# Non-local attention, causal multi-head attention and a mixture-of-experts layer, four batches

A Trainium2 kernel in raw Bass, and a series of changes to it. Each change is traced through the code, then its result is given.

The kernel runs a convolutional non-local attention, a layer norm, causal four-head attention, a second layer norm and an eight-expert gated feed-forward layer with residuals. Every engine but Sync walks the same `schedule()`: batch `b` runs step `k` in slot `2*b + k`, and within a slot the batches come in ascending order. TensorE writes the PSUM banks `A`, `PR`, `Q` and `M`; ScalarE and VectorE read them into SBUF tensors, and GpSimd makes the diagonal matrices that carry the softmax maxima back into the score matmuls. Sync loads most inputs by DMA, ScalarE loads the constants and conv biases, and Sync stores the two output halves. All ordering between engines comes from counted semaphores, many of them raised once per batch.

## The inputs

The reference program's inputs, by name, type and shape:

~~~text
x: float32 [4, 64, 16, 16]
L0_conv_Wg: float32 [32, 64]
L0_conv_bg: float32 [32]
L0_conv_Wt: float32 [32, 64]
L0_conv_bt: float32 [32]
L0_conv_Wp: float32 [32, 64]
L0_conv_bp: float32 [32]
L0_conv_Wo: float32 [64, 32]
L0_conv_bo: float32 [64]
L1_attn_W_attn: float32 [64, 192]
L1_attn_W_proj: float32 [64, 64]
L1_ffn_Wr: float32 [64, 8]
L1_ffn_br: float32 [8]
L1_ffn_W1: float32 [8, 64, 64]
L1_ffn_b1: float32 [8, 64]
L1_ffn_g1: float32 [8, 64]
L1_ffn_be1: float32 [8, 64]
L1_ffn_m1: float32 [8, 64]
L1_ffn_v1: float32 [8, 64]
L1_ffn_W2: float32 [8, 64, 64]
L1_ffn_b2: float32 [8, 64]
L1_ffn_g2: float32 [8, 64]
L1_ffn_be2: float32 [8, 64]
L1_ffn_m2: float32 [8, 64]
L1_ffn_v2: float32 [8, 64]
L1_ffn_Wo: float32 [8, 64, 64]
L1_ffn_bo: float32 [8, 64]
~~~

## The kernel

This version passes the check below.

~~~python
from contextlib import ExitStack
import numpy as np
import concourse.bass as bass
from concourse import mybir
F32 = mybir.dt.float32
F32R = mybir.dt.float32r
BF16 = mybir.dt.bfloat16
ALU = mybir.AluOpType
ACT = mybir.ActivationFunctionType
X = mybir.AxisListType.X
P = 128
MASKED = -3.0e38
EPS_LN = 1e-5
EPS_BN = 1e-3
C_IDENT, C_CAUSAL, C_ROLES, C_END = 0, 128, 256, 260
ROLE_THETA, ROLE_PHI, ROLE_Q, ROLE_K = range(4)
def shape_constants():
    c = np.zeros((P, C_END), np.float32)
    p = np.arange(P)
    c[:, C_IDENT:C_IDENT + P] = np.eye(P)
    c[:, C_CAUSAL:C_CAUSAL + P] = np.where(p[None, :] > p[:, None], MASKED, 0.0)
    c[:, C_ROLES + ROLE_THETA] = -((p // 32) % 2)
    c[:, C_ROLES + ROLE_PHI] = -((p // 64) % 2)
    c[:, C_ROLES + ROLE_Q] = -((p // 16) % 2)
    c[:, C_ROLES + ROLE_K] = -((p // 32) % 2)
    return c
def conv_attention_moe(nc, a):
    B, C, H, W = a["x"].shape
    N = H * W
    CI = a["L0_conv_Wg"].shape[0]
    NB = N // P
    HEADS, HS = 4, C // 4
    E = a["L1_ffn_W1"].shape[0]
    PAIRS = E * C // P
    assert (B, C, N, CI, NB, E, PAIRS) == (4, 64, 256, 32, 2, 8, 4)
    SB = 2
    VW = HS + 1
    CX = 2 * C + 1
    with ExitStack() as ctx:
        def sb(name, shape, dt=F32):
            return ctx.enter_context(nc.sbuf_tensor(name, shape, dt))
        def ps(name, shape):
            return ctx.enter_context(nc.psum_tensor(name, shape, F32))
        def sem(name):
            return ctx.enter_context(nc.semaphore(name))
        const = sb("const", [P, C_END])
        ident = const[:, C_IDENT:C_IDENT + P]
        role = [const[:, C_ROLES + i:C_ROLES + i + 1] for i in range(4)]
        neg_ident = sb("neg_ident", [P, P])
        ident_bf = sb("ident_bf", [P, P], BF16)
        causal_bf = sb("causal_bf", [P, P], BF16)
        ones_r = sb("ones_r", [P, P], F32R)
        ones_f = sb("ones_f", [P, P])
        conv_w = sb("conv_w", [CI, 3, C + 1])
        conv_wo = sb("conv_wo", [C, CI])
        conv_woT = sb("conv_woT", [CI, C])
        conv_th4 = sb("conv_th4", [C + 1, 2, P])
        conv_vx = sb("conv_vx", [C + 1, CX])
        attn_w = sb("attn_w", [P, 3 * C])
        attn_qk = sb("attn_qk", [P, 2, HEADS, HS])
        attn_qk_hi = sb("attn_qk_hi", [P, 2, HEADS, 4, HS], F32R)
        attn_qk_lo = sb("attn_qk_lo", [P, 2, HEADS, 4, HS], F32R)
        attn_v_hi = sb("attn_v_hi", [P, C], F32R)
        attn_v_lo = sb("attn_v_lo", [P, C], F32R)
        attn_proj = sb("attn_proj", [C, C])
        w1 = sb("w1", [P, E, C])
        w1_hi = sb("w1_hi", [P, E * C], F32R)
        w1_lo = sb("w1_lo", [P, E * C], F32R)
        w2 = sb("w2", [P, PAIRS, P])
        w2s = sb("w2s", [P, PAIRS, P])
        wo = sb("wo", [P, PAIRS, C])
        bn_rows = sb("bn_rows", [2 * 5 * PAIRS, P])
        bn = sb("bn", [P, 2, 5, PAIRS])
        bn_var = sb("bn_var", [P, 2, PAIRS])
        bn_rs = sb("bn_rs", [P, 2, PAIRS])
        bn_s = sb("bn_s", [P, 2, PAIRS])
        bn_d = sb("bn_d", [P, 2, PAIRS])
        bn_ds = sb("bn_ds", [P, 2, PAIRS])
        bn_c = sb("bn_c", [P, 2, PAIRS])
        bn_nc = sb("bn_nc", [P, PAIRS])
        s2_diag = sb("s2_diag", [P, PAIRS, P])
        c2_blk = sb("c2_blk", [P, PAIRS * E])
        wr = sb("wr", [P, E])
        wr4 = sb("wr4", [P, E])
        br = sb("br", [1, E])
        bo = sb("bo", [E, C])
        cmat = sb("cmat", [E, C])
        pair_sel = sb("pair_sel", [E, E, C])
        half = sb("half", [P, 2 * PAIRS])
        def per_batch(name, shape, dt=F32):
            return [sb(f"{name}{b}", shape, dt) for b in range(B)]
        x1 = sb("x1", [C + 1, B, N])
        f_tmp = per_batch("f_tmp", [P, 2, N], F32R)
        th_s = per_batch("th_s", [P, N], F32R)
        ph_s = per_batch("ph_s", [P, N], F32R)
        vx = per_batch("vx", [P, NB, CX])
        m1 = per_batch("m1", [P, NB])
        diag1 = per_batch("diag1", [P, NB, P], F32R)
        p1 = per_batch("p1", [P, NB, N])
        r1 = per_batch("r1", [P, NB])
        t1 = per_batch("t1", [P, NB, C])
        t2 = per_batch("t2", [P, NB, C])
        ln = [dict(st=per_batch(f"ln{i}_st", [P, NB, 6]), mv=per_batch(f"ln{i}_mv", [P, NB, 2]),
                   var=per_batch(f"ln{i}_var", [P, NB]), rs=per_batch(f"ln{i}_rs", [P, NB]),
                   xh=per_batch(f"ln{i}_xh", [P, NB, C]), xs=per_batch(f"ln{i}_xs", [P, NB, 2, C]))
              for i in range(2)]
        xT = per_batch("xT", [P, N], F32R)
        x2T = sb("x2T", [P, B, N], F32R)
        qk_tmp = per_batch("qk_tmp", [P, 2, 2 * N], F32R)
        q_s = per_batch("q_s", [P, 2, N], F32R)
        k_s = per_batch("k_s", [P, 2, N], F32R)
        v2 = per_batch("v2", [P, NB, HEADS, VW])
        m2 = per_batch("m2", [P, NB, HEADS])
        diag2 = per_batch("diag2", [P, HEADS, NB, P], F32R)
        p2 = per_batch("p2", [P, 3, 512])
        r2 = per_batch("r2", [P, NB * HEADS])
        y2 = per_batch("y2", [P, NB, C])
        yT = per_batch("yT", [C, N])
        h1 = sb("h1", [P, PAIRS, B * N])
        xsum = [sb(f"xsum{i}", [P, N]) for i in range(B - 1)]
        gm = sb("gm", [P, NB])
        gl = sb("gl", [P, NB, E])
        ge = sb("ge", [P, NB, E])
        gs = sb("gs", [P, NB])
        gr = sb("gr", [P, NB])
        gw = sb("gw", [P, NB, E])
        gwT = sb("gwT", [E, N])
        w_b = sb("w_b", [P, PAIRS, N])
        cw = sb("cw", [C, N])
        h2 = [sb(f"h2_{i}", [P, SB, N]) for i in range(4)]
        o_sb = [sb(f"o_sb{i}", [C, SB, N]) for i in range(B // SB)]
        A = ps("A", [P, 3, 512])
        PR = [ps(f"PR{i}", [P, 512]) for i in range(2)]
        Q = [ps(f"Q{i}", [P, 512]) for i in range(2)]
        M = ps("M", [P, 512])
        pv1 = M[:, 0:NB * (C + 1)].rearrange("p (n c) -> p n c", n=NB)
        vps = M[:, 130:130 + NB * C]
        pv2 = M[:, 258:258 + NB * HEADS * VW].rearrange("p (n c) -> p n c", c=VW)
        x_in = [sem(f"x_in{b}") for b in range(B)]
        const_in, convw_in, attnw_in, bn_in, ffnw_in, out_done = map(
            sem, ("const_in", "convw_in", "attnw_in", "bn_in", "ffnw_in", "out_done"))
        x_ones = sem("x_ones")
        filled = sem("filled")
        v_const = sem("v_const")
        conv_T, woT_ok, vx_w, th4_ok, vxw_ok = map(sem, ("conv_T", "woT_ok", "vx_w", "th4_ok", "vxw_ok"))
        aw_scaled, aw_hi, aw_ok = map(sem, ("aw_scaled", "aw_hi", "aw_ok"))
        w1_rounded, w1_ok = sem("w1_rounded"), sem("w1_ok")
        bn_T, bn_ok, bn_step, bn_pow, s2d_ok, s2_b, w2s_ok = map(
            sem, ("bn_T", "bn_ok", "bn_step", "bn_pow", "s2d_ok", "s2_b", "w2s_ok"))
        c2_ok, cm_ps, cm_ok, wr_ok, sel_ok = map(sem, ("c2_ok", "cm_ps", "cm_ok", "wr_ok", "sel_ok"))
        f_ps, vx_ps, f_rnd, f_split, vx_ok = map(sem, ("f_ps", "vx_ps", "f_rnd", "f_split", "vx_ok"))
        s1_ps, m1_ok, d1_ok, s1t_ps, p1_ok, pv1_ps, r1_ok, t1_ok = map(
            sem, ("s1_ps", "m1_ok", "d1_ok", "s1t_ps", "p1_ok", "pv1_ps", "r1_ok", "t1_ok"))
        for i, l in enumerate(ln):
            for n in ("stats", "aggr", "eps", "pow", "xh", "hi", "xs", "T", "TT"):
                l["s_" + n] = sem(f"ln{i}_s_{n}")
        q_ps, k_ps, v_ps, q_rnd, k_rnd, q_ok, k_ok, v_ok = map(
            sem, ("q_ps", "k_ps", "v_ps", "q_rnd", "k_rnd", "q_ok", "k_ok", "v_ok"))
        s2a_ps, s2b_ps, m2_ok, d2_ok, s2t_ps, p2_ok = map(
            sem, ("s2a_ps", "s2b_ps", "m2_ok", "d2_ok", "s2t_ps", "p2_ok"))
        pv2_ps, r2_ok, y_ok, yT_ps, yT_ok, pj_ps, t2_ok = map(
            sem, ("pv2_ps", "r2_ok", "y_ok", "yT_ps", "yT_ok", "pj_ps", "t2_ok"))
        rows_done = sem("rows_done")
        l1_ps, h1_ok, xsum_ok = map(sem, ("l1_ps", "h1_ok", "xsum_ok"))
        g_ps, g_step, g_exp, g_ok, gT_ps, gT_ok, wb_ps, wb_ok, cw_ps, cw_ok = map(
            sem, ("g_ps", "g_step", "g_exp", "g_ok", "gT_ps", "gT_ok", "wb_ps", "wb_ok", "cw_ps", "cw_ok"))
        l2_ps, h2_ok, l3_step, l3_ps, o_ok = map(sem, ("l2_ps", "h2_ok", "l3_step", "l3_ps", "o_ok"))
        STEPS, LAG = 13, 2
        def schedule():
            for s in range(STEPS + LAG * (B - 1)):
                for b in range(B):
                    if 0 <= s - LAG * b < STEPS:
                        yield s - LAG * b, b
        N_CONVW, N_ATTNW, N_BN, N_FFNW = 8, 3, 10, 9
        block = ctx.enter_context(nc.Block())
        @block.sync
        def _(sp):
            def load(dst, src, s):
                sp.dma_start(dst, src).then_inc(s, 16)
            xv = a["x"].rearrange("b c h w -> b c (h w)")
            for i, n in enumerate(("t", "p", "g")):
                load(conv_w[:, i, 0:C], a[f"L0_conv_W{n}"], convw_in)
            load(conv_wo[:, :], a["L0_conv_Wo"], convw_in)
            load(x1[0:C, 0, :], xv[0], x_in[0])
            load(x1[0:C, 1, :], xv[1], x_in[1])
            load(attn_w[0:C, :], a["L1_attn_W_attn"], attnw_in)
            load(attn_w[C:P, :], a["L1_attn_W_attn"], attnw_in)
            load(x1[0:C, 2, :], xv[2], x_in[2])
            load(x1[0:C, 3, :], xv[3], x_in[3])
            load(attn_proj[:, :], a["L1_attn_W_proj"], attnw_in)
            for i in range(2):
                for j, n in enumerate(("g", "b", "m", "v", "be")):
                    r = (5 * i + j) * PAIRS
                    load(bn_rows[r:r + PAIRS, :],
                         a[f"L1_ffn_{n}{i + 1}"].rearrange("e h -> (e h)").rearrange("(q p) -> q p", p=P), bn_in)
            w1_v = a["L1_ffn_W1"].rearrange("e d h -> d e h")
            load(w1[0:C, :, :], w1_v, ffnw_in)
            load(w1[C:P, :, :], w1_v, ffnw_in)
            sp.wait_ge(filled, 1)
            w2_v = a["L1_ffn_W2"].rearrange("(q t) h k -> t h q k", t=2)
            for t in range(2):
                load(w2[C * t:C * t + C, :, C * t:C * t + C], w2_v[t], ffnw_in)
            load(wo[:, :, :], a["L1_ffn_Wo"].rearrange("e h d -> (e h) d").rearrange("(q p) d -> p q d", p=P), ffnw_in)
            load(wr[0:C, :], a["L1_ffn_Wr"], ffnw_in)
            load(wr[C:P, :], a["L1_ffn_Wr"], ffnw_in)
            load(br[:, :], a["L1_ffn_br"].rearrange("(a e) -> a e", a=1), ffnw_in)
            load(bo[:, :], a["L1_ffn_bo"], ffnw_in)
            ov = a["out"].rearrange("b c h w -> b c (h w)").rearrange("b c n -> c b n")
            for s in range(B // SB):
                sp.wait_ge(o_ok, s + 1)
                sp.dma_start(ov[:, SB * s:SB * s + SB, :], o_sb[s][:, :, :]).then_inc(out_done, 16)
            sp.wait_ge(out_done, 16 * (B // SB))
        @block.gpsimd
        def _(pool):
            pool.memset(w2[:, :, :], 0.0).then_inc(filled, 1)
            pool.memset(ones_f[:, :], 1.0).then_inc(filled, 1)
            pool.memset(half[:, :], -0.5).then_inc(filled, 1)
            pool.memset(c2_blk[:, :], 0.0).then_inc(filled, 1)
            for b in range(B):
                pool.memset(v2[b][:, :, :, :], 1.0).then_inc(filled, 1)
            def diagonal(out, m, batch_dims):
                n = m.shape[1]
                return pool.tensor_tensor(out, neg_ident[:, :].unsqueeze(1).to_broadcast([P, n, P]),
                                          m.unsqueeze(2).to_broadcast([P, n, P]), ALU.mult)
            def root(i, b):
                pool.wait_ge(ln[i]["s_eps"], b + 1)
                pool.tensor_tensor(ln[i]["rs"][b][:, :], ln[i]["var"][b][:, :], half[:, 0:NB],
                                   ALU.pow).then_inc(ln[i]["s_pow"], 1)
            for step, b in schedule():
                if step == 1:
                    if b == 0:
                        pool.wait_ge(v_const, 3)
                        pool.wait_ge(filled, 3)
                    pool.wait_ge(m1_ok, b + 1)
                    diagonal(diag1[b][:, :, :], m1[b][:, :], 1).then_inc(d1_ok, 1)
                if step == 3:
                    root(0, b)
                    if b == 0:
                        pool.wait_ge(bn_step, 1)
                        pool.tensor_tensor(bn_rs[:, :, :].rearrange("p a q -> p (a q)"),
                                           bn_var[:, :, :].rearrange("p a q -> p (a q)"), half[:, :],
                                           ALU.pow).then_inc(bn_pow, 1)
                        pool.wait_ge(bn_step, 3)
                        pool.tensor_tensor(s2_diag[:, :, :], ident.unsqueeze(1).to_broadcast([P, PAIRS, P]),
                                           bn_s[:, 1, :].unsqueeze(2).to_broadcast([P, PAIRS, P]),
                                           ALU.mult).then_inc(s2d_ok, 1)
                if step == 6:
                    for i in range(NB):
                        pool.wait_ge(m2_ok, NB * b + i + 1)
                        diagonal(diag2[b][:, :, i, :], m2[b][:, i, :], 1).then_inc(d2_ok, 1)
                if step == 10:
                    root(1, b)
                if step == 11 and b > 0:
                    pool.wait_ge(ln[1]["s_TT"], b + 1)
                    if b > 1:
                        pool.wait_ge(xsum_ok, b - 1)
                    first = (x2T[:, 0, :].bitcast(F32) if b == 1 else xsum[b - 2][:, :])
                    pool.tensor_tensor(xsum[b - 1][:, :], first, x2T[:, b, :].bitcast(F32),
                                       ALU.add).then_inc(xsum_ok, 1)
        @block.scalar
        def _(act):
            act.dma_start(const[:, :], a["constants"]).then_inc(const_in, 16)
            for i, n in enumerate(("t", "p", "g")):
                act.dma_start(conv_w[:, i, C:C + 1],
                              a[f"L0_conv_b{n}"].rearrange("(c a) -> c a", a=1)).then_inc(convw_in, 16)
            act.dma_start(conv_vx[C:C + 1, C + 1:CX],
                          a["L0_conv_bo"].rearrange("(a c) -> a c", a=1)).then_inc(convw_in, 16)
            def copy(out, in_):
                return act.activation(out, in_, ACT.Copy)
            act.wait_ge(conv_T, 1)
            copy(conv_th4[:, :, :], Q[0][0:C + 1, 0:2 * P].rearrange("c (t p) -> c t p", t=2)).then_inc(th4_ok, 1)
            act.wait_ge(vx_w, 1)
            copy(conv_vx[:, 0:C], Q[1][0:C + 1, C:2 * C]).then_inc(vxw_ok, 1)
            def xT_copy(i, b, out, bank):
                act.wait_ge(ln[i]["s_T"], b + 1)
                copy(out, bank[:, 0:N]).then_inc(ln[i]["s_TT"], 1)
            for step, b in schedule():
                if step == 0:
                    act.wait_ge(f_ps, b + 1)
                    copy(f_tmp[b][:, :, :], Q[b % 2][:, :].rearrange("p (t n) -> p t n", t=2)).then_inc(f_rnd, 1)
                    act.wait_ge(vx_ps, b + 1)
                    copy(vx[b][:, :, :], PR[0][:, 0:NB * CX].rearrange("p (n c) -> p n c", n=NB)).then_inc(vx_ok, 1)
                if step == 2:
                    act.wait_ge(s1t_ps, b + 1)
                    act.activation(p1[b][:, :, :], Q[b % 2][:, :].rearrange("p (n i) -> p n i", n=NB),
                                   ACT.Exp).then_inc(p1_ok, 1)
                    if b == 0:
                        act.wait_ge(bn_T, 1)
                        copy(bn[:, :, :, :], A[:, 0, 0:10 * PAIRS].rearrange("p (a v q) -> p a v q", a=2, v=5))\
                            .then_inc(bn_ok, 1)
                if step == 4:
                    xT_copy(0, b, xT[b][:, :], PR[1])
                    if b == 0:
                        act.wait_ge(cm_ps, 1)
                        copy(cmat[:, :], A[0:E, 2, 0:C]).then_inc(cm_ok, 1)
                if step == 5:
                    act.wait_ge(v_ps, b + 1)
                    act.wait_ge(filled, 5 + b)
                    copy(v2[b][:, :, :, 0:HS], vps.rearrange("p (n h d) -> p n h d", n=NB, h=HEADS)).then_inc(v_ok, 1)
                    act.wait_ge(q_ps, b + 1)
                    copy(qk_tmp[b][:, 0, :], PR[0][:, :]).then_inc(q_rnd, 1)
                    act.wait_ge(k_ps, b + 1)
                    copy(qk_tmp[b][:, 1, :], PR[1][:, :]).then_inc(k_rnd, 1)
                if step == 7:
                    act.wait_ge(s2t_ps, b + 1)
                    act.activation(p2[b][:, :, :], A[:, :, :], ACT.Exp).then_inc(p2_ok, 1)
                if step == 9:
                    act.wait_ge(yT_ps, b + 1)
                    copy(yT[b][:, :], Q[0][0:C, 0:N]).then_inc(yT_ok, 1)
                if step == 11:
                    xT_copy(1, b, x2T[:, b, :], Q[1])
                if step == 12 and b % SB == SB - 1:
                    s = b // SB
                    if s == 0:
                        act.wait_ge(bn_step, 6)
                    for q in range(PAIRS):
                        n = PAIRS * s + q
                        act.wait_ge(l1_ps, n + 1)
                        act.activation(h1[:, q, SB * N * s:SB * N * (s + 1)], PR[n % 2][:, :], ACT.Relu,
                                       bias=bn_c[:, 0, q:q + 1], scale=bn_s[:, 0, q:q + 1]).then_inc(h1_ok, 1)
            act.wait_ge(g_step, 2)
            act.activation(ge[:, :, :], gl[:, :, :], ACT.Exp).then_inc(g_exp, 1)
            act.wait_ge(gT_ps, 1)
            copy(gwT[:, :], M[0:E, N:2 * N]).then_inc(gT_ok, 1)
            for i in range(2):
                act.wait_ge(wb_ps, i + 1)
                copy(w_b[:, 2 * i:2 * i + 2, :], A[:, i, :].rearrange("p (q n) -> p q n", q=2)).then_inc(wb_ok, 1)
            act.wait_ge(cw_ps, 1)
            copy(cw[:, :], M[0:C, 0:N]).then_inc(cw_ok, 1)
        @block.vector
        def _(v):
            def mul_add(out, in0, scalar, in1):
                return v.scalar_tensor_tensor(out=out, in0=in0, scalar=scalar, in1=in1, op0=ALU.mult, op1=ALU.add)
            v.memset(x1[C:C + 1, :, :], 1.0).then_inc(x_ones, 1)
            v.memset(ones_r[:, :].bitcast(F32), 1.0).then_inc(v_const, 1)
            v.wait_ge(const_in, 16)
            v.tensor_copy(conv_vx[0:C, C + 1:CX], ident[0:C, 0:C]).then_inc(v_const, 1)
            v.tensor_scalar(neg_ident[:, :], ident, -1.0, None, ALU.mult).then_inc(v_const, 1)
            v.tensor_copy(conv_vx[:, C:C + 1], ident[0:C + 1, C:C + 1]).then_inc(v_const, 1)
            v.tensor_copy(ident_bf[:, :], ident).then_inc(v_const, 1)
            v.tensor_copy(causal_bf[:, :], const[:, C_CAUSAL:C_CAUSAL + P]).then_inc(v_const, 1)
            v.tensor_copy(pair_sel[:, :, :], ident[0:E, 0:E].unsqueeze(2).to_broadcast([E, E, C])).then_inc(sel_ok, 1)
            v.wait_ge(conv_T, 2)
            v.tensor_copy(conv_woT[:, :], Q[1][0:CI, 0:C]).then_inc(woT_ok, 1)
            def attention_weights():
                v.wait_ge(attnw_in, 16 * N_ATTNW)
                v.tensor_scalar(attn_qk[:, 0, :, :], attn_w[:, 0:C].rearrange("p (h d) -> p h d", h=HEADS),
                                float(HS) ** -0.5, None, ALU.mult).then_inc(aw_scaled, 1)
                v.tensor_copy(attn_qk[:, 1, :, :], attn_w[:, C:2 * C].rearrange("p (h d) -> p h d", h=HEADS))\
                    .then_inc(aw_scaled, 1)
                v.tensor_copy(attn_v_hi[:, :], attn_w[:, 2 * C:3 * C]).then_inc(aw_hi, 1)
                v.wait_ge(aw_scaled, 2)
                four = [attn_qk[:, i, :, :].unsqueeze(2).to_broadcast([P, HEADS, 4, HS]) for i in range(2)]
                for i in range(2):
                    v.tensor_copy(attn_qk_hi[:, i, :, :, :], four[i]).then_inc(aw_hi, 1)
                v.wait_ge(aw_hi, 3)
                for i in range(2):
                    v.tensor_tensor(attn_qk_lo[:, i, :, :, :], four[i], attn_qk_hi[:, i, :, :, :].bitcast(F32),
                                    ALU.subtract).then_inc(aw_ok, 1)
                v.tensor_tensor(attn_v_lo[:, :], attn_w[:, 2 * C:3 * C], attn_v_hi[:, :].bitcast(F32),
                                ALU.subtract).then_inc(aw_ok, 1)
            def norm_parameters(part):
                g, bb, m, var, be = (bn[:, :, j, :] for j in range(5))
                if part == 0:
                    v.wait_ge(bn_ok, 1)
                    v.tensor_scalar(bn_var[:, :, :], var, EPS_BN, None, ALU.add).then_inc(bn_step, 1)
                    v.tensor_tensor(bn_d[:, :, :], bb, m, ALU.subtract).then_inc(bn_step, 1)
                    return
                v.wait_ge(bn_pow, 1)
                v.tensor_tensor(bn_s[:, :, :], g, bn_rs[:, :, :], ALU.mult).then_inc(bn_step, 1)
                v.wait_ge(bn_step, 3)
                v.tensor_tensor(bn_ds[:, :, :], bn_d[:, :, :], bn_s[:, :, :], ALU.mult).then_inc(bn_step, 1)
                v.wait_ge(bn_step, 4)
                v.tensor_tensor(bn_c[:, :, :], bn_ds[:, :, :], be, ALU.add).then_inc(bn_step, 1)
                v.wait_ge(bn_step, 5)
                v.tensor_scalar(bn_nc[:, :], bn_c[:, 1, :], -1.0, None, ALU.mult).then_inc(bn_step, 1)
                v.wait_ge(filled, 4)
                for t in range(2):
                    v.tensor_copy(c2_blk[C * t:C * t + C, t:t + (E + 2) * (PAIRS - 1) + 1:E + 2],
                                  bn_c[C * t:C * t + C, 1, :]).then_inc(c2_ok, 1)
            def expert_weights():
                v.wait_ge(ffnw_in, 16 * N_FFNW)
                w1f = w1[:, :, :].rearrange("p e h -> p (e h)")
                v.tensor_copy(w1_hi[:, :], w1f).then_inc(w1_rounded, 1)
                v.tensor_scalar(wr4[:, :], wr[:, :], 1.0 / B, None, ALU.mult).then_inc(wr_ok, 1)
                v.wait_ge(w1_rounded, 1)
                v.tensor_tensor(w1_lo[:, :], w1f, w1_hi[:, :].bitcast(F32), ALU.subtract).then_inc(w1_ok, 1)
            def layer_norm(i, b, t, ready):
                l = ln[i]
                v.wait_ge(ready, b + 1)
                for n in range(NB):
                    v.bn_stats(l["st"][b][:, n, :], t[:, n, :]).then_inc(l["s_stats"], 1)
                for n in range(NB):
                    v.wait_ge(l["s_stats"], NB * b + n + 1)
                    v.bn_aggr(l["mv"][b][:, n, :], l["st"][b][:, n, :]).then_inc(l["s_aggr"], 1)
                v.wait_ge(l["s_aggr"], NB * (b + 1))
                v.tensor_scalar(l["var"][b][:, :], l["mv"][b][:, :, 1], EPS_LN, None, ALU.add).then_inc(l["s_eps"], 1)
            def normed(i, b, t):
                l = ln[i]
                v.wait_ge(l["s_pow"], b + 1)
                for n in range(NB):
                    v.tensor_scalar(l["xh"][b][:, n, :], t[:, n, :], l["mv"][b][:, n, 0:1], l["rs"][b][:, n:n + 1],
                                    ALU.subtract, ALU.mult).then_inc(l["s_xh"], 1)
                v.wait_ge(l["s_xh"], NB * (b + 1))
                v.tensor_copy(l["xs"][b][:, :, 0, :].bitcast(F32R), l["xh"][b][:, :, :]).then_inc(l["s_hi"], 1)
                v.wait_ge(l["s_hi"], b + 1)
                v.tensor_tensor(l["xs"][b][:, :, 1, :], l["xh"][b][:, :, :], l["xs"][b][:, :, 0, :],
                                ALU.subtract).then_inc(l["s_xs"], 1)
            for step, b in schedule():
                if step == 0:
                    v.wait_ge(f_rnd, b + 1)
                    for i, (out, r) in enumerate(((th_s, ROLE_THETA), (ph_s, ROLE_PHI))):
                        mul_add(out[b][:, :], f_tmp[b][:, i, :].bitcast(F32), role[r],
                                Q[b % 2][:, i * N:(i + 1) * N]).then_inc(f_split, 1)
                    if b == 0:
                        attention_weights()
                if step == 1:
                    v.wait_ge(s1_ps, b + 1)
                    v.tensor_reduce(m1[b][:, :], Q[(b + 1) % 2][:, :].rearrange("p (n j) -> p n j", n=NB), X,
                                    ALU.max).then_inc(m1_ok, 1)
                if step == 2 and b == 0:
                    norm_parameters(0)
                    expert_weights()
                if step == 3:
                    v.wait_ge(pv1_ps, b + 1)
                    v.reciprocal(r1[b][:, :], pv1[:, :, C]).then_inc(r1_ok, 1)
                    v.wait_ge(r1_ok, b + 1)
                    v.wait_ge(vx_ok, b + 1)
                    for n in range(NB):
                        i = mul_add(t1[b][:, n, :], pv1[:, n, 0:C], r1[b][:, n:n + 1], vx[b][:, n, C + 1:CX])
                    i.then_inc(t1_ok, 1)
                    layer_norm(0, b, t1[b], t1_ok)
                    if b == 0:
                        norm_parameters(1)
                    normed(0, b, t1[b])
                if step == 4 and b == 0:
                    v.wait_ge(s2_b, 1)
                    v.tensor_tensor(w2s[:, :, :], w2[:, :, :], A[:, 1, :].rearrange("p (q k) -> p q k", q=PAIRS),
                                    ALU.mult).then_inc(w2s_ok, 1)
                if step == 5:
                    for i, (out, r, rnd, ok) in enumerate(((q_s, ROLE_Q, q_rnd, q_ok), (k_s, ROLE_K, k_rnd, k_ok))):
                        v.wait_ge(rnd, b + 1)
                        mul_add(out[b][:, :, :].rearrange("p g n -> p (g n)"), qk_tmp[b][:, i, :].bitcast(F32),
                                role[r], PR[i][:, :]).then_inc(ok, 1)
                if step == 6:
                    v.wait_ge(s2a_ps, b + 1)
                    v.tensor_reduce(m2[b][:, 0, :], A[:, 0, :].rearrange("p (h j) -> p h j", h=HEADS), X,
                                    ALU.max).then_inc(m2_ok, 1)
                    v.wait_ge(s2b_ps, 2 * (b + 1))
                    v.tensor_reduce(m2[b][:, 1, :].rearrange("p (g t) -> p t g", t=2),
                                    A[:, 1:3, :].rearrange("p t (g j) -> p t g j", g=2), X,
                                    ALU.max).then_inc(m2_ok, 1)
                if step == 8:
                    v.wait_ge(pv2_ps, b + 1)
                    v.reciprocal(r2[b][:, :], pv2[:, :, HS]).then_inc(r2_ok, 1)
                    v.wait_ge(r2_ok, b + 1)
                    v.tensor_tensor(y2[b][:, :, :].rearrange("p n (h d) -> p (n h) d", h=HEADS), pv2[:, :, 0:HS],
                                    r2[b][:, :].unsqueeze(2).to_broadcast([P, NB * HEADS, HS]),
                                    ALU.mult).then_inc(y_ok, 1)
                if step == 10:
                    v.wait_ge(pj_ps, b + 1)
                    v.tensor_tensor(t2[b][:, :, :], Q[0][:, N:N + NB * C].rearrange("p (n c) -> p n c", n=NB),
                                    t1[b][:, :, :], ALU.add).then_inc(t2_ok, 1)
                    layer_norm(1, b, t2[b], t2_ok)
                    normed(1, b, t2[b])
            v.wait_ge(g_ps, 1)
            logits = M[:, 0:NB * E].rearrange("p (n e) -> p n e", n=NB)
            v.tensor_reduce(gm[:, :], logits, X, ALU.max).then_inc(g_step, 1)
            v.wait_ge(g_step, 1)
            v.tensor_tensor(gl[:, :, :], logits, gm[:, :].unsqueeze(2).to_broadcast([P, NB, E]),
                            ALU.subtract).then_inc(g_step, 1)
            v.wait_ge(g_exp, 1)
            v.tensor_reduce(gs[:, :], ge[:, :, :], X, ALU.add).then_inc(g_step, 1)
            v.wait_ge(g_step, 3)
            v.reciprocal(gr[:, :], gs[:, :]).then_inc(g_step, 1)
            v.wait_ge(g_step, 4)
            v.tensor_tensor(gw[:, :, :], ge[:, :, :], gr[:, :].unsqueeze(2).to_broadcast([P, NB, E]),
                            ALU.mult).then_inc(g_ok, 1)
            ring = [Q[0], Q[1], PR[0], PR[1]]
            for s in range(B // SB):
                for q in range(PAIRS):
                    n = PAIRS * s + q
                    v.wait_ge(l2_ps, n + 1)
                    v.wait_ge(wb_ok, q // 2 + 1)
                    if n >= len(h2):
                        v.wait_ge(l3_step, n - len(h2) + 1)
                    v.scalar_tensor_tensor(out=h2[n % 4][:, :, :], in0=ring[n % 4][:, :].rearrange("p (b n) -> p b n", b=SB),
                                           scalar=bn_nc[:, q:q + 1],
                                           in1=w_b[:, q, :].unsqueeze(1).to_broadcast([P, SB, N]),
                                           op0=ALU.max, op1=ALU.mult).then_inc(h2_ok, 1)
                v.wait_ge(l3_ps, s + 1)
                v.wait_ge(cw_ok, 1)
                v.tensor_tensor(o_sb[s][:, :, :], A[0:C, 2 * (1 - s), :].rearrange("p (b n) -> p b n", b=SB),
                                cw[:, :].unsqueeze(1).to_broadcast([C, SB, N]), ALU.add).then_inc(o_ok, 1)
        @block.tensor
        def _(pe):
            def mm(out, lhsT, rhs, start=True, stop=True, **k):
                return pe.matmul(out, lhsT, rhs, start=start, stop=stop, **k)
            pe.wait_ge(const_in, 16)
            pe.wait_ge(convw_in, 16 * N_CONVW)
            four = ident[0:CI, 0:CI].unsqueeze(1).to_broadcast([CI, 4, CI])
            for i in range(2):
                last = mm(Q[0][0:C + 1, i * P:(i + 1) * P].rearrange("p (r c) -> p r c", r=4), conv_w[:, i, :], four)
            last.then_inc(conv_T, 1)
            pe.transpose(Q[1][0:CI, 0:C], conv_wo[:, :], ident[0:C, 0:C]).then_inc(conv_T, 1)
            pe.wait_ge(woT_ok, 1)
            mm(Q[1][0:C + 1, C:2 * C], conv_w[:, 2, :], conv_woT[:, :]).then_inc(vx_w, 1)
            def transposed(i, b, bank):
                pe.wait_ge(ln[i]["s_xs"], b + 1)
                for n in range(NB):
                    last = pe.transpose(bank[:, n * P:(n + 1) * P],
                                        ln[i]["xs"][b][:, n, :, :].rearrange("p t c -> p (t c)"), ident)
                last.then_inc(ln[i]["s_T"], 1)
            for step, b in schedule():
                if step == 0:
                    pe.wait_ge(x_in[b], 16)
                    if b == 0:
                        pe.wait_ge(x_ones, 1)
                        pe.wait_ge(th4_ok, 1)
                    else:
                        pe.wait_ge(m1_ok, b)
                        pe.wait_ge(vx_ok, b)
                    for i in range(2):
                        last = mm(Q[b % 2][:, i * N:(i + 1) * N], conv_th4[:, i, :], x1[:, b, :])
                    last.then_inc(f_ps, 1)
                    if b == 0:
                        pe.wait_ge(v_const, 4)
                        pe.wait_ge(vxw_ok, 1)
                    if b >= 3:
                        pe.wait_ge(q_ok, b - 2)
                    for n in range(NB):
                        last = mm(PR[0][:, n * CX:(n + 1) * CX], x1[:, b, n * P:(n + 1) * P], conv_vx[:, :])
                    last.then_inc(vx_ps, 1)
                if step == 1:
                    pe.wait_ge(f_split, 2 * (b + 1))
                    if b > 0:
                        pe.wait_ge(p1_ok, b)
                    for n in range(NB):
                        last = mm(Q[(b + 1) % 2][:, n * N:(n + 1) * N], th_s[b][:, n * P:(n + 1) * P], ph_s[b][:, :])
                    last.then_inc(s1_ps, 1)
                    if b == 0:
                        pe.wait_ge(bn_in, 16 * N_BN)
                        pe.transpose(A[:, 0, 0:10 * PAIRS], bn_rows[:, :], ident[0:10 * PAIRS, 0:10 * PAIRS])\
                            .then_inc(bn_T, 1)
                if step == 2:
                    for n in range(NB):
                        out = Q[b % 2][:, n * N:(n + 1) * N]
                        mm(out, ph_s[b][:, n * P:(n + 1) * P], th_s[b][:, :], stop=False)
                        if n == 0:
                            pe.wait_ge(d1_ok, b + 1)
                        last = mm(out, ones_r[:, :], diag1[b][:, :, :].rearrange("p n i -> p (n i)"), start=False)
                    last.then_inc(s1t_ps, 1)
                if step == 3:
                    pe.wait_ge(p1_ok, b + 1)
                    pe.wait_ge(vx_ok, b + 1)
                    if b > 0:
                        pe.wait_ge(v_ok, b)
                    if b > 2:
                        pe.wait_ge(y_ok, b - 2)
                    for i in range(NB):
                        for j in range(NB):
                            last = mm(pv1[:, i, :], p1[b][:, j, i * P:(i + 1) * P], vx[b][:, j, 0:C + 1],
                                      start=(j == 0), stop=(j == NB - 1))
                    last.then_inc(pv1_ps, 1)
                if step == 4:
                    if b > 0:
                        pe.wait_ge(k_ok, b)
                    if b == 0:
                        pe.wait_ge(s2d_ok, 1)
                        pe.wait_ge(filled, 2)
                        mm(A[:, 1, :], ones_f[:, :], s2_diag[:, :, :].rearrange("p q k -> p (q k)")).then_inc(s2_b, 1)
                        pe.wait_ge(c2_ok, 2)
                        pe.wait_ge(ffnw_in, 16 * N_FFNW)
                        for q in range(PAIRS):
                            mm(A[0:E, 2, 0:C], c2_blk[:, q * E:(q + 1) * E], wo[:, q, :], start=(q == 0), stop=False)
                        mm(A[0:E, 2, 0:C], ident[0:E, 0:E], bo[:, :], start=False).then_inc(cm_ps, 1)
                    transposed(0, b, PR[1])
                if step == 5:
                    pe.wait_ge(ln[0]["s_TT"], b + 1)
                    if b == 0:
                        pe.wait_ge(aw_ok, 3)
                    pe.wait_ge(t1_ok, b + 1)
                    if b > 1:
                        pe.wait_ge(y_ok, b - 1)
                    for n in range(NB):
                        for part, w in enumerate((attn_v_hi, attn_v_lo)):
                            last = mm(vps[:, n * C:(n + 1) * C], xT[b][:, n * P:(n + 1) * P], w[:, :],
                                      start=(part == 0), stop=(part == 1))
                    last.then_inc(v_ps, 1)
                    pe.wait_ge(vx_ok, min(b + 3, B))
                    for i, (bank, ps_sem) in enumerate(((PR[0], q_ps), (PR[1], k_ps))):
                        for g in range(2):
                            for part, w in enumerate((attn_qk_hi, attn_qk_lo)):
                                last = mm(bank[:, g * N:(g + 1) * N],
                                          w[:, i, 2 * g:2 * g + 2, :, :].rearrange("p h r d -> p (h r d)"),
                                          xT[b][:, :], start=(part == 0), stop=(part == 1))
                        last.then_inc(ps_sem, 1)
                def rows(s, h, cols):
                    return s[b][64 * (h % 2):64 * (h % 2) + 64, h // 2, cols]
                def masked_pair(out, t, left, right, cols, mask_l, mask_r, start, stop):
                    for g in range(2):
                        mm(out[:, g, :], rows(left, 2 * g + t, cols), rows(right, 2 * g + t, cols),
                           start=(start and g == 0), stop=False)
                    l, r = mask_l[:, :], mask_r[:, :].unsqueeze(1).to_broadcast([P, 2, P])
                    return mm(out, l, r, start=False, stop=stop)
                first, second, both = slice(0, P), slice(P, N), slice(0, N)
                if step == 6:
                    pe.wait_ge(q_ok, b + 1)
                    pe.wait_ge(k_ok, b + 1)
                    if b > 0:
                        pe.wait_ge(p2_ok, b)
                    else:
                        pe.wait_ge(bn_ok, 1)
                        pe.wait_ge(w2s_ok, 1)
                        pe.wait_ge(cm_ok, 1)
                        pe.wait_ge(v_const, 6)
                    mixed = A[:, 0, :].rearrange("p (g t j) -> p t g j", g=2, t=2)
                    def second_queries(t):
                        bank = A[:, 1 + t, :].rearrange("p (g j) -> p g j", g=2)
                        for g in range(2):
                            mm(bank[:, g, :], rows(q_s, 2 * g + t, second), rows(k_s, 2 * g + t, both),
                               start=(g == 0), stop=False)
                        mm(bank[:, :, second], ident_bf[:, :], causal_bf[:, :].unsqueeze(1).to_broadcast([P, 2, P]),
                           start=False).then_inc(s2b_ps, 1)
                    masked_pair(mixed[:, 0, :, :], 0, q_s, k_s, first, ident_bf, causal_bf, True, False)\
                        .then_inc(rows_done, 1)
                    second_queries(0)
                    pe.wait_ge(rows_done, 2 * b + 1)
                    masked_pair(mixed[:, 1, :, :], 1, q_s, k_s, first, ident_bf, causal_bf, False, True)\
                        .then_inc(s2a_ps, 1)
                    second_queries(1)
                if step == 7:
                    pe.wait_ge(m2_ok, NB * (b + 1))
                    mixed = A[:, 2, :].rearrange("p (g t i) -> p t g i", g=2, t=2)
                    def first_keys(t):
                        bank = A[:, t, :].rearrange("p (g i) -> p g i", g=2)
                        for g in range(2):
                            mm(bank[:, g, :], rows(k_s, 2 * g + t, first), rows(q_s, 2 * g + t, both),
                               start=(g == 0), stop=False)
                        mm(bank[:, :, first], causal_bf[:, :], ident_bf[:, :].unsqueeze(1).to_broadcast([P, 2, P]),
                           start=False, stop=False)
                    masked_pair(mixed[:, 0, :, :], 0, k_s, q_s, second, causal_bf, ident_bf, True, False)\
                        .then_inc(rows_done, 1)
                    first_keys(0)
                    first_keys(1)
                    pe.wait_ge(rows_done, 2 * b + 2)
                    masked_pair(mixed[:, 1, :, :], 1, k_s, q_s, second, causal_bf, ident_bf, False, False)
                    pe.wait_ge(d2_ok, NB * (b + 1))
                    by_head = diag2[b][:, :, :, :].rearrange("p (g t) n i -> p t g (n i)", t=2)
                    for t in range(2):
                        mm(A[:, t, :].rearrange("p (g i) -> p g i", g=2), ones_r[:, :], by_head[:, t, :, :], start=False)
                    mm(A[:, 2, :].rearrange("p (h i) -> p h i", h=HEADS), ones_r[:, :], diag2[b][:, :, 1, :],
                       start=False).then_inc(s2t_ps, 1)
                if step == 8:
                    pe.wait_ge(p2_ok, b + 1)
                    pe.wait_ge(v_ok, b + 1)
                    pe.wait_ge(v_ok, min(b + 2, B))
                    pe.wait_ge(t1_ok, min(b + 3, B))
                    if b > 0:
                        pe.wait_ge(y_ok, b)
                    for h in range(HEADS):
                        early = p2[b][:, h % 2, (h // 2) * N:(h // 2 + 1) * N]
                        late = p2[b][:, 2, h * P:(h + 1) * P]
                        mm(pv2[:, h, :], early[:, first], v2[b][:, 0, h, :])
                        mm(pv2[:, HEADS + h, :], early[:, second], v2[b][:, 0, h, :], stop=False)
                        last = mm(pv2[:, HEADS + h, :], late, v2[b][:, 1, h, :], start=False)
                    last.then_inc(pv2_ps, 1)
                if step == 9:
                    pe.wait_ge(y_ok, b + 1)
                    pe.wait_ge(m1_ok, B)
                    if b > 0:
                        pe.wait_ge(t2_ok, b)
                    for n in range(NB):
                        last = pe.transpose(Q[0][0:C, n * P:(n + 1) * P], y2[b][:, n, :], ident)
                    last.then_inc(yT_ps, 1)
                if step == 10:
                    pe.wait_ge(yT_ok, b + 1)
                    for n in range(NB):
                        last = mm(Q[0][:, N + n * C:N + (n + 1) * C], yT[b][:, n * P:(n + 1) * P], attn_proj[:, :])
                    last.then_inc(pj_ps, 1)
                if step == 11:
                    pe.wait_ge(p1_ok, B)
                    if b > 0:
                        pe.wait_ge(ln[1]["s_TT"], b)
                    transposed(1, b, Q[1])
                if step == 12 and b % SB == SB - 1:
                    s = b // SB
                    pe.wait_ge(ln[1]["s_TT"], b + 1)
                    if s == 0:
                        pe.wait_ge(w1_ok, 1)
                        pe.wait_ge(q_ok, B)
                        pe.wait_ge(k_ok, B)
                    for q in range(PAIRS):
                        n = PAIRS * s + q
                        if n >= 2:
                            pe.wait_ge(h1_ok, n - 1)
                        for part, w in enumerate((w1_hi, w1_lo)):
                            last = mm(PR[n % 2][:, :], w[:, q * P:(q + 1) * P],
                                      x2T[:, SB * s:SB * (s + 1), :].rearrange("p b n -> p (b n)"),
                                      start=(part == 0), stop=(part == 1))
                        last.then_inc(l1_ps, 1)
            pe.wait_ge(xsum_ok, B - 1)
            pe.wait_ge(wr_ok, 1)
            pe.wait_ge(y_ok, B)
            for n in range(NB):
                out = M[:, n * E:(n + 1) * E]
                mm(out, xsum[B - 2][:, n * P:(n + 1) * P], wr4[:, :], stop=False)
                last = mm(out, ones_f[0:1, :], br[:, :], start=False)
            last.then_inc(g_ps, 1)
            ring = [Q[0], Q[1], PR[0], PR[1]]
            def second_layer(s, q):
                n = PAIRS * s + q
                pe.wait_ge(h1_ok, PAIRS * s + q + 1)
                if n == 0:
                    pe.wait_ge(t2_ok, B)
                if n == 1:
                    pe.wait_ge(ln[1]["s_TT"], B)
                if n in (2, 3):
                    pe.wait_ge(h1_ok, 2 * PAIRS)
                if n >= 4:
                    pe.wait_ge(h2_ok, n - 3)
                mm(ring[n % 4][:, :], w2s[:, q, :], h1[:, q, SB * N * s:SB * N * (s + 1)]).then_inc(l2_ps, 1)
            def third_layer(s, q):
                n = PAIRS * s + q
                out = A[0:C, 2 * (1 - s), :]
                pe.wait_ge(h2_ok, n + 1)
                last = mm(out, wo[:, q, :], h2[n % 4][:, :, :].rearrange("p b n -> p (b n)"), start=(q == 0),
                          stop=False)
                last.then_inc(l3_step, 1)
                if q == PAIRS - 1:
                    for i in range(SB * NB):
                        last = mm(out[:, i * P:(i + 1) * P], t2[SB * s + i // NB][:, i % NB, :], ident,
                                  start=False, stop=(i == SB * NB - 1))
                    last.then_inc(l3_ps, 1)
            second_layer(0, 0)
            pe.wait_ge(g_ok, 1)
            for n in range(NB):
                last = pe.transpose(M[0:E, N + n * P:N + (n + 1) * P], gw[:, n, :], ident)
            last.then_inc(gT_ps, 1)
            second_layer(0, 1)
            pe.wait_ge(gT_ok, 1)
            pe.wait_ge(sel_ok, 1)
            pe.wait_ge(p2_ok, B)
            for q in range(PAIRS):
                last = mm(A[:, q // 2, (q % 2) * N:(q % 2 + 1) * N],
                          pair_sel[:, 2 * q:2 * q + 2, :].rearrange("e t c -> e (t c)"), gwT[:, :])
                if q % 2:
                    last.then_inc(wb_ps, 1)
            mm(M[0:C, 0:N], cmat[:, :], gwT[:, :]).then_inc(cw_ps, 1)
            second_layer(0, 2)
            second_layer(0, 3)
            for s in range(B // SB):
                if s == 1:
                    pe.wait_ge(wb_ok, 2)
                for q in range(PAIRS):
                    third_layer(s, q)
                    if s + 1 < B // SB:
                        second_layer(s + 1, q)
_INS = ["x", "L0_conv_Wg", "L0_conv_bg", "L0_conv_Wt", "L0_conv_bt", "L0_conv_Wp", "L0_conv_bp", "L0_conv_Wo",
        "L0_conv_bo", "L1_attn_W_attn", "L1_attn_W_proj", "L1_ffn_Wr", "L1_ffn_br", "L1_ffn_W1", "L1_ffn_b1",
        "L1_ffn_g1", "L1_ffn_be1", "L1_ffn_m1", "L1_ffn_v1", "L1_ffn_W2", "L1_ffn_b2", "L1_ffn_g2", "L1_ffn_be2",
        "L1_ffn_m2", "L1_ffn_v2", "L1_ffn_Wo", "L1_ffn_bo"]
def kernel(**inputs):
    import numpy as _np
    import concourse.bacc as _bacc
    from concourse import mybir as _mybir
    from concourse.bass_utils import run_bass_kernel_spmd as _run
    nc = _bacc.Bacc("TRN2", target_bir_lowering=False, num_devices=1)
    arrays, args = {}, {}
    for name in _INS + ["constants"]:
        v = shape_constants() if name == "constants" else _np.ascontiguousarray(inputs[name])
        arrays[f"in_{name}_dram"] = v
        args[name] = nc.dram_tensor(f"in_{name}_dram", v.shape, _mybir.dt.from_np(v.dtype), kind="ExternalInput").ap()
    args["out"] = nc.dram_tensor("out_0_dram", inputs["x"].shape, _mybir.dt.float32, kind="ExternalOutput").ap()
    conv_attention_moe(nc, args)
    r = _run(nc, [arrays], core_ids=[0])
    return r.results[0]["out_0_dram"]
~~~

## The check

Each version is built for the chip and then run in the instruction-level simulator with its race detector on. The run must end, and the outputs must be finite and agree with the reference within bounds. A version can fail by a data race (a PSUM bank conflict among them), a semaphore race, a deadlock, NaN or inf, wrong values, a read of memory that it has not written, or a refusal by the build. The simulator fills memory that was never written with NaN and refuses most reads of bytes that still belong to an earlier tile.

## Change 1, to the kernel above

~~~diff
--- before.py
+++ after.py
@@ -166,6 +166,7 @@
             sem, ("g_ps", "g_step", "g_exp", "g_ok", "gT_ps", "gT_ok", "wb_ps", "wb_ok", "cw_ps", "cw_ok"))
         l2_ps, h2_ok, l3_step, l3_ps, o_ok = map(sem, ("l2_ps", "h2_ok", "l3_step", "l3_ps", "o_ok"))
         STEPS, LAG = 13, 2
+        WARM_UP = 14
         def schedule():
             for s in range(STEPS + LAG * (B - 1)):
                 for b in range(B):
@@ -245,6 +246,8 @@
                                            bn_s[:, 1, :].unsqueeze(2).to_broadcast([P, PAIRS, P]),
                                            ALU.mult).then_inc(s2d_ok, 1)
                 if step == 6:
+                    if b > 1:
+                        pool.wait_ge(s2t_ps, b - 1)
                     for i in range(NB):
                         pool.wait_ge(m2_ok, NB * b + i + 1)
                         diagonal(diag2[b][:, :, i, :], m2[b][:, i, :], 1).then_inc(d2_ok, 1)
@@ -303,6 +306,8 @@
                     copy(qk_tmp[b][:, 1, :], PR[1][:, :]).then_inc(k_rnd, 1)
                 if step == 7:
                     act.wait_ge(s2t_ps, b + 1)
+                    if b > 1:
+                        act.wait_ge(pv2_ps, b - 1)
                     act.activation(p2[b][:, :, :], A[:, :, :], ACT.Exp).then_inc(p2_ok, 1)
                 if step == 9:
                     act.wait_ge(yT_ps, b + 1)
~~~

The change defines `WARM_UP`, which nothing uses yet, and adds for `b > 1` a GpSimd wait on `s2t_ps` before the `diag2` products and a ScalarE wait on `pv2_ps` before the `p2` exponential. Two things are to be checked: whether `s2t_ps` can reach `b - 1` without work queued behind the GpSimd wait, and whether `pv2_ps` can reach `b - 1` without work queued behind the ScalarE wait.

`s2t_ps` rises once per batch, at the end of TensorE's step 7. GpSimd's new wait stands in slot `2*b + 6` and asks for batches 0 to `b - 2`, the last of which runs step 7 in slot `2*b + 3`. The line behind it, `pool.wait_ge(m2_ok, NB * b + i + 1)`, needs `s2a_ps` of batch `b`. TensorE's step 6 passes `pe.wait_ge(p2_ok, b)` before raising that, and ScalarE's exponential of batch `b - 1` first waited for `s2t_ps` at `b`. The `m2_ok` wait therefore already implies the new one, and no instruction stands between the two.

`pv2_ps` rises once per batch in step 8. Before the new ScalarE wait stands `act.wait_ge(s2t_ps, b + 1)`, met by TensorE's step 7 of batch `b` in slot `2*b + 7`. In slot `2*b + 5` TensorE passed step 9 of batch `b - 2`, which waits for `y_ok` at `b - 1`; VectorE raises that count only after its own wait for `pv2_ps` at `b - 1`. The new wait is already true when ScalarE reaches it, so neither wait can close a circle.

Verdict: it passes the check.

Result: the version passed the check.

## Change 2, to the kernel above

~~~diff
--- before.py
+++ after.py
@@ -675,6 +675,8 @@
                     last.then_inc(yT_ps, 1)
                 if step == 10:
                     pe.wait_ge(yT_ok, b + 1)
+                    if b > 0:
+                        pe.wait_ge(t2_ok, b)
                     for n in range(NB):
                         last = mm(Q[0][:, N + n * C:N + (n + 1) * C], yT[b][:, n * P:(n + 1) * P], attn_proj[:, :])
                     last.then_inc(pj_ps, 1)
@@ -701,7 +703,7 @@
                         last.then_inc(l1_ps, 1)
             pe.wait_ge(xsum_ok, B - 1)
             pe.wait_ge(wr_ok, 1)
-            pe.wait_ge(y_ok, B)
+            pe.wait_ge(t1_ok, B)
             for n in range(NB):
                 out = M[:, n * E:(n + 1) * E]
                 mm(out, xsum[B - 2][:, n * P:(n + 1) * P], wr4[:, :], stop=False)
@@ -734,6 +736,8 @@
                     last.then_inc(l3_ps, 1)
             second_layer(0, 0)
             pe.wait_ge(g_ok, 1)
+            pe.wait_ge(y_ok, B)
+            pe.wait_ge(v_ok, B)
             for n in range(NB):
                 last = pe.transpose(M[0:E, N + n * P:N + (n + 1) * P], gw[:, n, :], ident)
             last.then_inc(gT_ps, 1)
~~~

The change adds a `t2_ok` wait before the projection matmuls, makes the gate-logit matmuls wait on `t1_ok` instead of `y_ok`, and puts `y_ok` and `v_ok` waits before the `gw` transposes. Two things are to be checked: whether every read of `pv2` in bank `M` is ordered before the logit matmuls write `M`, and whether `t2_ok` can reach `b` while TensorE waits in step 10.

`y_ok` rises once per batch, on the `y2` product, which is VectorE's last read of `pv2`. The `reciprocal` that reads `pv2` before it is covered by `v.wait_ge(r2_ok, b + 1)`. Step 9 of batch 3 holds `pe.wait_ge(y_ok, b + 1)`, which is 4, and it precedes the logit matmuls in TensorE's program. All four batches have left `pv2` before `M[:, 0:16]` is written. Step 8 has also awaited `v_ok` at 4 through `min(b + 2, B)`, and the new `t1_ok` wait asks for 4, one per batch.

`t2_ok` rises once per batch in VectorE's step 10. TensorE's new wait asks for `b`, which covers batches 0 to `b - 1`. Step 9 of the same batch holds `pe.wait_ge(t2_ok, b)` earlier in TensorE's program with the same value, so the count is there when step 10 is reached. VectorE's part for batch `b - 1` needs `pj_ps` at `b`, raised by TensorE in slot `2*b + 8`, ahead of slot `2*b + 10`. The `y_ok` and `v_ok` waits before the `gw` transposes ask for 4, counts already awaited.

Verdict: it passes the check.

Result: the version passed the check.

## Change 3, to the kernel above

~~~diff
--- before.py
+++ after.py
@@ -87,6 +87,7 @@
         cmat = sb("cmat", [E, C])
         pair_sel = sb("pair_sel", [E, E, C])
         half = sb("half", [P, 2 * PAIRS])
+        warm = sb("warm", [P, 512], BF16)
         def per_batch(name, shape, dt=F32):
             return [sb(f"{name}{b}", shape, dt) for b in range(B)]
         x1 = sb("x1", [C + 1, B, N])
@@ -140,6 +141,7 @@
         const_in, convw_in, attnw_in, bn_in, ffnw_in, out_done = map(
             sem, ("const_in", "convw_in", "attnw_in", "bn_in", "ffnw_in", "out_done"))
         x_ones = sem("x_ones")
+        warm_ok = sem("warm_ok")
         filled = sem("filled")
         v_const = sem("v_const")
         conv_T, woT_ok, vx_w, th4_ok, vxw_ok = map(sem, ("conv_T", "woT_ok", "vx_w", "th4_ok", "vxw_ok"))
@@ -166,6 +168,7 @@
             sem, ("g_ps", "g_step", "g_exp", "g_ok", "gT_ps", "gT_ok", "wb_ps", "wb_ok", "cw_ps", "cw_ok"))
         l2_ps, h2_ok, l3_step, l3_ps, o_ok = map(sem, ("l2_ps", "h2_ok", "l3_step", "l3_ps", "o_ok"))
         STEPS, LAG = 13, 2
+        WARM_UP = 14
         def schedule():
             for s in range(STEPS + LAG * (B - 1)):
                 for b in range(B):
@@ -331,6 +334,7 @@
         def _(v):
             def mul_add(out, in0, scalar, in1):
                 return v.scalar_tensor_tensor(out=out, in0=in0, scalar=scalar, in1=in1, op0=ALU.mult, op1=ALU.add)
+            v.memset(warm[:, :], 0.0).then_inc(warm_ok, 1)
             v.memset(x1[C:C + 1, :, :], 1.0).then_inc(x_ones, 1)
             v.memset(ones_r[:, :].bitcast(F32), 1.0).then_inc(v_const, 1)
             v.wait_ge(const_in, 16)
@@ -496,6 +500,9 @@
         def _(pe):
             def mm(out, lhsT, rhs, start=True, stop=True, **k):
                 return pe.matmul(out, lhsT, rhs, start=start, stop=stop, **k)
+            pe.wait_ge(warm_ok, 1)
+            for _ in range(WARM_UP):
+                mm(M[:, :], warm[:, 0:P], warm[:, :])
             pe.wait_ge(const_in, 16)
             pe.wait_ge(convw_in, 16 * N_CONVW)
             four = ident[0:CI, 0:CI].unsqueeze(1).to_broadcast([CI, 4, CI])
~~~

The change allocates a bf16 buffer `warm`, zeroes it on VectorE, and has TensorE wait on `warm_ok` and run `WARM_UP` matmuls from it into `M` before its other work. Two things are to be checked: whether `warm` and all other `sb` tensors together fit in an SBUF partition, and whether everything later read from `M` is freshly written by matmuls that discard the warm-up contents.

`sb` keeps every tensor for the whole kernel, and each row is padded to 32 bytes, so the sizes add up. `const` through `half` take 29,024 bytes per partition. `x1` through `yT` take 145,408, among them 4 × 6,144 for `p2` and 4 × 4,096 each for `qk_tmp` and `diag2`. `h1` through `h2` take 34,080 and `o_sb[0]` takes 2,048, together 210,560. The 512 bf16 columns of `warm` make it 211,584.

The Trainium skill's page "SBUF — State Buffer" gives 224 KiB per partition less 16 KiB of descriptor scratch, or 212,992 bytes. No more than 1,408 remain when `o_sb[1]`, the last tensor, asks for `SB * N` fp32 columns, 2,048 bytes. Its 64 partitions do not reduce that, since the bytes are reserved on all 128.

Bank `M` holds no second fault. The warm-up writes zeros with `start=True`, and the later groups in `pv1`, `vps`, `pv2` and the logits each open with `start=True`, which overwrites them. The allocation comes before any instruction is traced, so the kernel is never built.

Verdict: the build refuses it.

Result: the version was refused by the build.

~~~text
AssertionError: ran out of SBUF while allocating tensor o_sb1 (dt.float32[64, 2, 256]); need 2048B, have 1248B (base=228096, top=229344)
  line 782, in kernel: conv_attention_moe(nc, args)
  line 132, in conv_attention_moe: o_sb = [sb(f"o_sb{i}", [C, SB, N]) for i in range(B // SB)]
  line 41, in sb: return ctx.enter_context(nc.sbuf_tensor(name, shape, dt))
~~~

## Change 4, on top of change 1

~~~diff
--- before.py
+++ after.py
@@ -87,8 +87,11 @@
         cmat = sb("cmat", [E, C])
         pair_sel = sb("pair_sel", [E, E, C])
         half = sb("half", [P, 2 * PAIRS])
+        warm = sb("warm", [P, 512], BF16)
         def per_batch(name, shape, dt=F32):
             return [sb(f"{name}{b}", shape, dt) for b in range(B)]
+        def two(name, shape, dt=F32):
+            return [sb(f"{name}{i}", shape, dt) for i in range(2)] * (B // 2)
         x1 = sb("x1", [C + 1, B, N])
         f_tmp = per_batch("f_tmp", [P, 2, N], F32R)
         th_s = per_batch("th_s", [P, N], F32R)
@@ -106,13 +109,13 @@
               for i in range(2)]
         xT = per_batch("xT", [P, N], F32R)
         x2T = sb("x2T", [P, B, N], F32R)
-        qk_tmp = per_batch("qk_tmp", [P, 2, 2 * N], F32R)
+        qk_tmp = two("qk_tmp", [P, 2, 2 * N], F32R)
         q_s = per_batch("q_s", [P, 2, N], F32R)
         k_s = per_batch("k_s", [P, 2, N], F32R)
         v2 = per_batch("v2", [P, NB, HEADS, VW])
         m2 = per_batch("m2", [P, NB, HEADS])
-        diag2 = per_batch("diag2", [P, HEADS, NB, P], F32R)
-        p2 = per_batch("p2", [P, 3, 512])
+        diag2 = two("diag2", [P, HEADS, NB, P], F32R)
+        p2 = two("p2", [P, 3, 512])
         r2 = per_batch("r2", [P, NB * HEADS])
         y2 = per_batch("y2", [P, NB, C])
         yT = per_batch("yT", [C, N])
@@ -140,6 +143,7 @@
         const_in, convw_in, attnw_in, bn_in, ffnw_in, out_done = map(
             sem, ("const_in", "convw_in", "attnw_in", "bn_in", "ffnw_in", "out_done"))
         x_ones = sem("x_ones")
+        warm_ok = sem("warm_ok")
         filled = sem("filled")
         v_const = sem("v_const")
         conv_T, woT_ok, vx_w, th4_ok, vxw_ok = map(sem, ("conv_T", "woT_ok", "vx_w", "th4_ok", "vxw_ok"))
@@ -246,8 +250,6 @@
                                            bn_s[:, 1, :].unsqueeze(2).to_broadcast([P, PAIRS, P]),
                                            ALU.mult).then_inc(s2d_ok, 1)
                 if step == 6:
-                    if b > 1:
-                        pool.wait_ge(s2t_ps, b - 1)
                     for i in range(NB):
                         pool.wait_ge(m2_ok, NB * b + i + 1)
                         diagonal(diag2[b][:, :, i, :], m2[b][:, i, :], 1).then_inc(d2_ok, 1)
@@ -300,6 +302,8 @@
                     act.wait_ge(v_ps, b + 1)
                     act.wait_ge(filled, 5 + b)
                     copy(v2[b][:, :, :, 0:HS], vps.rearrange("p (n h d) -> p n h d", n=NB, h=HEADS)).then_inc(v_ok, 1)
+                    if b > 1:
+                        act.wait_ge(k_ok, b - 1)
                     act.wait_ge(q_ps, b + 1)
                     copy(qk_tmp[b][:, 0, :], PR[0][:, :]).then_inc(q_rnd, 1)
                     act.wait_ge(k_ps, b + 1)
@@ -336,6 +340,7 @@
         def _(v):
             def mul_add(out, in0, scalar, in1):
                 return v.scalar_tensor_tensor(out=out, in0=in0, scalar=scalar, in1=in1, op0=ALU.mult, op1=ALU.add)
+            v.memset(warm[:, :], 0.0).then_inc(warm_ok, 1)
             v.memset(x1[C:C + 1, :, :], 1.0).then_inc(x_ones, 1)
             v.memset(ones_r[:, :].bitcast(F32), 1.0).then_inc(v_const, 1)
             v.wait_ge(const_in, 16)
@@ -501,6 +506,9 @@
         def _(pe):
             def mm(out, lhsT, rhs, start=True, stop=True, **k):
                 return pe.matmul(out, lhsT, rhs, start=start, stop=stop, **k)
+            pe.wait_ge(warm_ok, 1)
+            for _ in range(WARM_UP):
+                mm(M[:, :], warm[:, 0:P], warm[:, :])
             pe.wait_ge(const_in, 16)
             pe.wait_ge(convw_in, 16 * N_CONVW)
             four = ident[0:CI, 0:CI].unsqueeze(1).to_broadcast([CI, 4, CI])
~~~

The change halves `qk_tmp`, `diag2` and `p2` to two alternating buffers each, drops the GpSimd `s2t_ps` wait, adds a ScalarE `k_ok` wait, and adds warm-up matmuls from `warm` into `M`. Two things are to be checked: whether `m2_ok` orders each `diag2` rewrite after batch `b - 2`'s matmuls read it, and whether `k_ok` orders each `qk_tmp` rewrite after both VectorE reads of batch `b - 2`.

`two` repeats two tensors, so batches `b` and `b - 2` share each buffer. `diag2` is read by the `ones_r` matmuls of step 7, the last of which raises `s2t_ps`; matmuls complete in program order, as the Trainium skill's page "TensorE: Matmul & The Clock Gate" states. GpSimd's wait for `m2_ok` at `2*b + 1` or more needs `s2a_ps` of batch `b`. TensorE passed `pe.wait_ge(p2_ok, b)` before that, and ScalarE's exponential of batch `b - 1` had waited for `s2t_ps` at `b`. Batch `b - 2` supplied increment `b - 1`, so its reads are over.

VectorE reads half 0 of `qk_tmp` and raises `q_ok`, then half 1 and raises `k_ok`. `act.wait_ge(k_ok, b - 1)` covers half 1. For half 0, TensorE's step 6 of batch `b - 2` awaits `q_ok` at `b - 1` in slot `2*b + 2`, before slot `2*b + 5` raises the `q_ps` that ScalarE awaits.

`p2` keeps its `pv2_ps` wait. The halving frees 28,672 bytes against 1,024 for `warm`, and the groups in `pv1`, `vps`, `pv2` and the logits each open with `start=True`, which overwrites the warm-up zeros.

Verdict: it passes the check.

Result: the version passed the check.

## Change 5, on top of change 2

~~~diff
--- before.py
+++ after.py
@@ -669,7 +669,7 @@
                     pe.wait_ge(y_ok, b + 1)
                     pe.wait_ge(m1_ok, B)
                     if b > 0:
-                        pe.wait_ge(t2_ok, b)
+                        pe.wait_ge(yT_ok, b)
                     for n in range(NB):
                         last = pe.transpose(Q[0][0:C, n * P:(n + 1) * P], y2[b][:, n, :], ident)
                     last.then_inc(yT_ps, 1)
~~~

The change makes the step 9 transposes of `y2` into `Q[0]` wait, for `b > 0`, on `yT_ok` instead of `t2_ok`. Two things are to be checked: whether VectorE's `t2` read of `Q[0]` for batch `b - 1` is ordered before batch `b`'s transposes write that bank, and whether ScalarE's copy into `yT` for batch `b - 1` is complete before its source columns are overwritten.

VectorE's `t2` sum for batch `b - 1` reads `Q[0][:, N:N + NB * C]` in step 10, slot `2*b + 8`. Batch `b`'s transposes write columns 0 to 255 of the same bank in slot `2*b + 9`, behind `pe.wait_ge(y_ok, b + 1)`. The `y2` product that raises this count is VectorE's step 8 of batch `b`, also in slot `2*b + 8`, and there batch `b - 1` comes first. After its `t2` sum VectorE enters `layer_norm(1, b, t2[b], t2_ok)`, whose `v.wait_ge(ready, b + 1)` for that batch means `t2_ok` at `b`. VectorE cannot reach the `y2` product until the sum has completed, so `y_ok` at `b + 1` carries the order that the replaced wait gave.

ScalarE's copy `copy(yT[b][:, :], Q[0][0:C, 0:N])` raises `yT_ok` once per batch. `pe.wait_ge(yT_ok, b)` therefore covers batches 0 to `b - 1`, exactly those whose source columns are about to be overwritten. Each batch has its own `yT`. TensorE already awaited the same count in step 10 of batch `b - 1`, one slot earlier, so the wait cannot block.

Verdict: it passes the check.

Result: the version passed the check.
